# Two-layer graph attention network over 412500 edges with 86 edge relations

A Trainium2 kernel in raw Bass, and a series of changes to it. Each change is traced through the code, then its result is given.

Each of 128 partitions walks 3224 edges in 52 groups of 62 through four `g0` buffers. Groups 0 to 3 gather all 62 columns of feature rows by indirect DMA. Later groups gather only the first `KP` columns, and the last `PC` come from one-hot matmuls: VectorE builds `hot_e`, TensorE turns it, ScalarE copies it to `hot`, TensorE multiplies it with the `split` rows into `picked`, and VectorE reduces the products into `best` and then into `g0`. VectorE computes scores, a running maximum and scans, ScalarE takes exponentials and writes `r0`, and SyncE stores it; a second layer then builds a per-node table by matmul and repeats the edge walk. All engines are ordered by explicit semaphore counts.

## The inputs

The reference program's inputs, by name, type and shape:

~~~text
x: float32 [12500, 32]
src: int32 [412500]
dst: int32 [412500]
edge_type_86: int32 [412500]
L0_gnn_attn_w: float32 [64]
L1_gnn_weight: float32 [16, 32, 32]
L1_gnn_w_comp: float32 [86, 16]
L1_gnn_self_loop_weight: float32 [32, 32]
L1_gnn_A1_w: float32 [32, 32]
L1_gnn_A1_b: float32 [32]
L1_gnn_A2_w: float32 [32, 32]
L1_gnn_A2_b: float32 [32]
L1_gnn_rel_emb: float32 [86, 32]
~~~

## The kernel

This version passes the check below. Parts that the changes do not touch are left out, as marked.

~~~python
from contextlib import ExitStack
import concourse.bass as bass
from concourse import mybir
fp32 = mybir.dt.float32
bf16 = mybir.dt.bfloat16
u32 = mybir.dt.uint32
ALU = mybir.AluOpType
ACT = mybir.ActivationFunctionType
AX = mybir.AxisListType
P = 128
N, D, E = 12500, 32, 412500
RELS, BASES = 86, 16
J = 98
NP = P * J
K = 62
GROUPS = 52
T = K * GROUPS
EP = P * T
EB = 512
NEB = EP // EB
SB = 14
SH = SB // 2
# ... lines 23 to 25 left out
KT = T - GROUPS1 * K1
NB = 4
QUADS = GROUPS // NB
F0 = D + 2
W0 = D + 2
R8 = 16
RP = -(-RELS // R8)
SLOTS = RP * R8
X1 = R8
M1 = X1 + 2 * D
W1 = M1 + R8 * D
STORED = (RP - 1) * W1 + M1 + (RELS - (RP - 1) * R8) * D
CN = 3 * D + SLOTS
CHUNKS = 7
TB = 3
JQ = J // CHUNKS
WC = RELS * D + CN
PB = 512 // D
BIG = 1.0e38
FAR = 4.0e6
SLOPE = 0.01
EPS = 1e-5
FROM, PC = 4, 6
PG = GROUPS - FROM
KP = K - PC
NA = 112
PARTS_A = NP // NA
QA, IA = 8, 14
FT = D + 1
A1, A2, A3 = PARTS_A, PARTS_A + 7, PARTS_A + 11
TOPS = PARTS_A + 15
OHB = 3
FLOOR = 2.0 ** 100
PB0 = -(-PC // OHB)
HB = -(-PC // PB0)
CHUNKS0 = PC * QA
assert PARTS_A * NA == NP and QA * IA == NA and NA == 7 * 16 and TOPS < P and FT * IA <= 512
assert 2 * (GROUPS - NB + 1) == J and PB == R8 and GROUPS1 % 2 == 0 and 0 < KT < K1
assert E <= EP and T * (P - 1) < E and N <= NP and EP % EB == 0 and J % SB == 0
class Order:
    def __init__(self, engine, sem):
        self.engine, self.sem, self.count = engine, sem, 0
    def done(self, ins):
        ins.then_inc(self.sem, 1)
        self.count += 1
        self.engine.wait_ge(self.sem, self.count)
def build(nc, x, src, dst, etype, attn_w, weight, w_comp, self_w, a1_w, a1_b, a2_w, a2_b, rel_emb, out):
    def dram(name, shape, dt=fp32):
        return nc.dram_tensor(name, shape, dt, kind="Internal").ap()
    src_d = dram("src_padded", (EP, 1), u32)
    row_d = dram("row_of_edge", (EP, 1), u32)
    rel_d = dram("relation_in_row", (EP, 1), u32)
    dst_d = dram("dst_float", (EP, 1))
# ... lines 79 to 88 left out
    with ExitStack() as ctx:
        def sb(name, shape, dt=fp32):
            return ctx.enter_context(nc.sbuf_tensor(name, shape, dt))
        def sem(name):
            return ctx.enter_context(nc.semaphore(name))
# ... lines 94 to 104 left out
        ones3 = sb("ones", [3, P], bf16)
        identb = sb("identity_b", [P, P], bf16)
        basis = shared[0:BASES, WC + WC // 2:WC + WC // 2 + D * D]
        comp_t = sb("w_comp_t", [BASES, RELS])
# ... lines 109 to 123 left out
        last = sb("last_edge_index", [P, J], u32)
        idx = sb("edge_row_index", [P, NB, K], u32)
        one = sb("chunk_scalars", [P, 16])
        first_u = sb("first_dst_index", [P, 1], u32)
# ... lines 128 to 141 left out
        LOW = 25800
        AW = LOW + T
# ... lines 144 to 160 left out
        def take(shape, dt=None):
            v = view(place_at[0], shape, dt)
            n = 1
            for size in shape:
                n *= size
            place_at[0] += n
            return v
# ... lines 168 to 176 left out
        place_at[0] = 0
        g0_from_top = view(LOW - NB * K * F0, [NB, K, F0])
        g0 = [g0_from_top[:, NB - 1 - b, :, :] for b in range(NB)]
        feat0 = agg[:, :, :].rearrange("p j c -> p (j c)")[:, 0:J * F0].rearrange("p (j c) -> p j c", c=F0)
        r0 = take([K, W0])
# ... lines 182 to 194 left out
        split = [part.rearrange("p q (f i) -> p q f i", i=IA) for part in split]
        hot_e = take([PC, P // 2], bf16)
        hot = take([PC, P // 2], bf16)
        keys = [take([PG, PC // 2], bf16) for _ in range(4)]
        spare0 = h[:, :, :].rearrange("p j c -> p (j c)")
        half_a = NA // 2
        half_rows = [take([half_a, F0]), spare0[:, 0:half_a * F0].rearrange("p (a c) -> p a c", c=F0)]
        assert place_at[0] <= LOW - NB * K * F0
        best = spare0[:, 0:PC * QA * FT].rearrange("p (k q f) -> p k q f", q=QA, f=FT)
        src_p, m_p, t_p = (sdst_e[:, i * PG * PC:(i + 1) * PG * PC].rearrange("p (g k) -> p g k", k=PC).bitcast(u32)
                           for i in range(3))
        tops = sdst_e[:, 3 * PG * PC:3 * PG * PC + 4 * NA].rearrange("p (a n) -> p a n", n=NA)
        tb = view(0, [TB, RP, W1])
        place_at[0] = TB * RP * W1
# ... lines 209 to 226 left out
        ps = ctx.enter_context(nc.psum_tensor("ps", [P, 8, 512], fp32))
# ... lines 228 to 238 left out
        row_of_part = ps[:, 7, 6 * K + 3:6 * K + 3 + NA]
        picked = [ps[:, 4 + i, 0:FT * IA].rearrange("p (f i) -> p f i", i=IA) for i in range(OHB)]
        turned = [ps[:, 4 + i, :].rearrange("p (k e) -> p k e", e=P) for i in range(OHB)]
        zp = ps[:, 0:2, :].rearrange("p b c -> p (b c)")[:, 0:D * (K1 + 1)].rearrange("p (c k) -> p c k", k=K1 + 1)
        msp = zp
# ... lines 244 to 287 left out
        s_idx_first = sem("s_idx_first")
        s_idx0 = [sem(f"s_idx0_{i}") for i in range(NB)]
        s_g0 = [sem(f"s_g0_{i}") for i in range(NB)]
        s_g0_free = sem("s_g0_free")
# ... lines 292 to 356 left out
        STEP = 2 * TB
        ready = [0] + list(range(TB + 1, J - 1, STEP)) + [J]
        PARTS = len(ready) - 1
# ... lines 360 to 362 left out
        AHEAD = 2 * JQ
        ZEROED = 16 * (GROUPS + J // 2)
        INDEX, START = 10, 10
# ... lines 366 to 368 left out
        e_rest, n_rest = E - whole * T, N - whole * J
        def edges(ap, lo, hi):
            return ap[lo * T:hi * T].rearrange("(p t) -> p t", t=T)
        def nodes(ap, lo, hi):
            return ap[lo * J:hi * J, :].rearrange("(p j) c -> p j c", j=J)
        def flat(ap):
            return ap.rearrange("p c k -> p (c k)")
        def by_edge(ap):
            return ap[:, :, 1:].rearrange("p c k -> p k c")
        def spread(ap, shape):
            return ap.unsqueeze(len(ap.shape)).to_broadcast(shape)
        block = ctx.enter_context(nc.Block())
        @block.sync
        def _(sp):
            sp.wait_ge(s_set, 1)
            for lo, hi in cuts:
                sp.dma_start(xt[lo:hi, :, :], nodes(x, lo, hi)).then_inc(s_x, 16)
            sp.dma_start(xt[whole:P, 0:n_rest, :],
                         x[whole * J:N, :].rearrange("(p j) c -> p j c", p=1)).then_inc(s_x, 16)
# ... lines 388 to 390 left out
            def load_edges(tile, ap, landed):
                ap = ap.bitcast(u32)
                for lo, hi in cuts:
                    sp.dma_start(tile[lo:hi, :], edges(ap, lo, hi)).then_inc(landed, 16)
                sp.dma_start(tile[whole:P, 0:e_rest],
                             ap[whole * T:E].rearrange("(p t) -> p t", p=1)).then_inc(landed, 16)
# ... lines 397 to 462 left out
            for to, parts in ((wa, (middle, low, high)), (wb, (low, high, middle))):
                for i, part in enumerate(parts):
                    sp.dma_start(to[(i + 1) * D:(i + 2) * D, :], part[0:D, :]).then_inc(s_wplaced, 16)
            sp.wait_ge(s_src_d, 16)
            z1_h = z1_d.rearrange("(p k t) c -> p k (t c)", p=P, t=K // 2)
            r0_c = r0_d.rearrange("(p t) c -> p t c", t=T)
            def store0(b, g, turn):
                sp.wait_ge(s_r0, g + 1)
                sp.dma_start(r0_c[:, bass.ds(g * K, K), :], r0).then_inc(s_r0_d[b], 16)
                sp.wait_ge(s_r0_d[b], 16 * turn)
                sp.sem_inc(s_r0_free, 1)
                sp.dma_start(z1_h[:, bass.ds(g * 2, 2), :], zeros[:, :].unsqueeze(1).to_broadcast([P, 2, K * D // 2])) \
                    .then_inc(s_zero1_d, 16)
            t_j = table_d.rearrange("(p j r) c -> p j (r c)", j=J, r=RP)
            def clear_unused(g):
                sp.dma_start(t_j[:, bass.ds(g * 2, 2), STORED:RP * W1],
                             zeros[:, 0:RP * W1 - STORED].unsqueeze(1).to_broadcast([P, 2, RP * W1 - STORED])) \
                    .then_inc(s_zero1_d, 16)
            for it in range(0, QUADS - 1):
                for b in range(NB):
                    store0(b, NB * it + b, it + 1)
                    clear_unused(NB * it + b)
                    sp.dma_start(idx[:, b, :], src_c[:, bass.ds((NB * it + b + NB) * K, K)]).then_inc(s_idx0[b], 16)
            for b in range(NB):
                store0(b, GROUPS - NB + b, QUADS)
                if b == 0:
                    clear_unused(GROUPS - NB)
            for b in range(2):
                sp.wait_ge(s_g0[b], 16 * (K + KP * (QUADS - 1)))
                sp.dma_start(idx[:, b, 0:K1], row_c[:, b * K1:(b + 1) * K1]).then_inc(s_idx1[b], 16)
            def store_table(b, n):
                sp.wait_ge(s_ev_act, 6 * n + 12)
                sp.wait_ge(s_ev_dve, 3 * n + 6)
                sp.dma_start(t_j[:, bass.ds(n, 1), 0:STORED].rearrange("p a c -> p (a c)"),
                             tb[:, b, :, :].rearrange("p r c -> p (r c)")[:, 0:STORED]).then_inc(s_tb[b], 16)
# ... lines 498 to 512 left out
            def load1(at, k=K1):
                sp.dma_start(z1[:, 0:k, :], z1_c[:, bass.ds(at, k), :]).then_inc(s_z1, 16)
            def load_rel(b, at, k=K1):
                sp.dma_start(rel[:, b, 0:k], rel_c[:, bass.ds(at, k)]).then_inc(s_rel[b], 16)
            def store1(b, g, turn, k=K1):
                sp.wait_ge(s_r1, g + 1)
                sp.dma_start(r1_c[:, bass.ds(g * K1, k), :], r1[:, 0:k, :]).then_inc(s_r1_d[b], 16)
                sp.wait_ge(s_r1_d[b], 16 * turn)
                sp.sem_inc(s_r1_free, 1)
# ... lines 522 to 544 left out
            for q in range(J // JQ):
                sp.wait_ge(s_out, q + 1)
                at = slice(q * JQ, (q + 1) * JQ)
                for lo, hi in cuts:
                    sp.dma_start(nodes(out, lo, hi)[:, at, :], xt[lo:hi, at, :]).then_inc(s_out_d, 16)
                    stores += 1
                n = min(n_rest - q * JQ, JQ)
                if n > 0:
                    at = slice(q * JQ, q * JQ + n)
                    sp.dma_start(out[whole * J:N, :].rearrange("(p j) c -> p j c", p=1)[:, at, :],
                                 xt[whole:P, at, :]).then_inc(s_out_d, 16)
# ... lines 556 to 563 left out
        def _(pool):
            def gather(tile, table, index, done):
                pool.indirect_dma_start(tile, None, table, bass.IndirectOffsetOnAxis(ap=index, axis=0)) \
                    .then_inc(done, 16)
# ... lines 568 to 576 left out
            pool.wait_ge(s_feat0_d, 16)
            def first0(b, lo=0, hi=K):
                pool.wait_ge(s_idx_first, 1)
                for k in range(lo, hi):
                    gather(g0[b][:, k, :], feat0_d, idx[:, b, k:k + 1], s_g0[b])
            first0(0)
            first0(1)
# ... lines 584 to 596 left out
            def score_at_start(j):
                pool.indirect_dma_start(z0_d, bass.IndirectOffsetOnAxis(ap=scat[:, j:j + 1], axis=0),
                                        small[:, j:j + 1], None, bounds_check=EP - 1, oob_is_err=False) \
                    .then_inc(s_z0_d, 16)
# ... lines 601 to 607 left out
            for it in range(1, QUADS):
                for b in range(NB):
                    pool.wait_ge(s_idx0[b], 16 * it)
                    pool.wait_ge(s_g0_free, NB * it + b - 1)
                    pool.nop(nofuse=True)
                    for k in range(KP):
                        gather(g0[b][:, k, :], feat0_d, idx[:, b, k:k + 1], s_g0[b])
            def fix(rows, width, all_stored, groups, turn):
                pool.wait_ge(all_stored, groups + 1)
                gather(crow[:, 0:width], rows, cedge_u[:, 0:1], s_crow)
                pool.wait_ge(s_cfix, turn)
                pool.indirect_dma_start(rows, bass.IndirectOffsetOnAxis(ap=cedge_u[:, 0:1], axis=0),
                                        cfix[:, 0:width], None).then_inc(s_cfix_d, 16)
                pool.wait_ge(s_cfix_d, 16 * turn)
# ... lines 622 to 625 left out
            for j in range(J):
                for i in range(j + AHEAD, min(j + AHEAD + 1, J)):
                    gather(agg[:, i, :], r0_d, last[:, i:i + 1], s_agg0[part_of[i]])
                pool.wait_ge(s_ev_act, 6 * j + 12)
# ... lines 630 to 656 left out
        def _(act):
# ... lines 658 to 665 left out
            act.wait_ge(s_pool_init, 5)
            act.activation(identb[:, :], ident[:, :], ACT.Copy).then_inc(s_identb, 1)
            act.wait_ge(s_wps, 1)
            per = 5
            for q in range(0, D, per):
                n = min(per, D - q)
                act.activation(wall[0:D, 0:RELS * D].rearrange("i (r o) -> i o r", o=D)[:, q:q + n, :],
                               ps[0:D, q // per, 0:n * RELS].rearrange("i (o r) -> i o r", r=RELS),
# ... lines 674 to 678 left out
            act.wait_ge(s_wparts, 1)
            act.wait_ge(s_z0, 16)
            act.activation(z0p, z0, ACT.Copy).then_inc(s_z0p, 1)
            act.wait_ge(s_sde, 1)
            act.activation(sdp, sdst_e[:, 0:K], ACT.Copy).then_inc(s_sdp, 1)
            def soft0(g, u, more):
                b = u % 2
                act.wait_ge(s_d0, g + 1)
                if more:
                    act.activation(sdp, sdst_e[:, bass.ds((g + 1) * K, K)], ACT.Copy).then_inc(s_sdp, 1)
                act.wait_ge(s_r0_free, g + 1)
                act.activation(r0[:, :, D + 1], m0[:, b, 1:K + 1], ACT.Copy)
                act.activation(x0b, d0[:, K:2 * K], ACT.Exp).then_inc(s_x0, 1)
                act.activation(x0x[:, :, 1:K + 1], d0[:, 0:K].unsqueeze(1).to_broadcast([P, D, K]), ACT.Exp) \
                    .then_inc(s_x0x, 1)
                act.wait_ge(s_scan0, g + 1)
                act.activation(r0[:, :, 0:D + 1], by_edge(r0t), ACT.Copy).then_inc(s_r0, 1)
            def take_turned(n):
                for i in range(HB):
                    at = slice(PB0 * i, min(PB0 * i + PB0, PC))
                    act.wait_ge(s_turned, HB * n + i + 1)
                    act.activation(hot[0:TOPS, at, :], turned[i][0:TOPS, 0:at.stop - at.start, :], ACT.Copy) \
                        .then_inc(s_hot, 1)
            for g in range(GROUPS):
                if FROM <= g + 1 < GROUPS:
                    take_turned(g + 1 - FROM)
                soft0(g, g % NB, g < GROUPS - 1)
            act.wait_ge(s_cd, 1)
            act.activation(cd[0:D + 1, :], cd[0:D + 1, :], ACT.Exp).then_inc(s_cx, 1)
            act.wait_ge(s_ce, 1)
            act.activation(one[:, 9:11], one[:, 9:11], ACT.Exp).then_inc(s_cex, 1)
            def root(c):
                at = slice(ready[c], ready[c + 1])
                act.wait_ge(s_sqrt_in, 1 + c)
                act.activation(rstd[:, at], small[:, at], ACT.Sqrt).then_inc(s_sqrt, 1)
            root(0)
            act.sem_inc(s_ev_act, 6)
            def take_transposed(b):
                act.activation(hT[:, b, :], ps[:, 7, 0:2 * P], ACT.Copy).then_inc(s_hT, 1)
# ... lines 718 to 745 left out
            def relation(b, turn, k=K1):
                act.wait_ge(s_rel[b], 16 * turn)
                act.activation(relp[b][:, 0:k], rel[:, b, 0:k], ACT.Copy)
            def y_starts(g, k=K1, same=contx, y=zp):
                act.activation(same[:, :, 1:], cont[:, bass.ds(g * K1, k)].unsqueeze(1).to_broadcast([P, D, k]),
                               ACT.Copy)
                act.activation(y[:, :, 0], ylast[:, :], ACT.Copy)
                act.wait_ge(s_z1, 16 * (g + 1))
                act.activation(by_edge(y), z1[:, 0:k, :], ACT.Copy).then_inc(s_zp, 1)
            def edges1(g, b, turn, k=K1, scanned=r1t, k_next=K1, same=contx, y=zp):
                act.wait_ge(s_lg, g + 1)
                act.activation(th[:, 0:k], lg[:, 0:k], ACT.Tanh, scale=float(D) ** -0.5).then_inc(s_th, 1)
                act.wait_ge(s_r1_free, g + 1)
                act.activation(r1[:, 0:k, D:2 * D], g1[:, b, 0:k, X1 + D:M1], ACT.Copy).then_inc(s_self, 1)
                if turn is not None:
                    relation(1 - b, turn, k_next)
                act.wait_ge(s_scan1, g + 1)
                if turn is not None:
                    y_starts(g + 1, k_next, same, y)
                act.activation(r1[:, 0:k, 0:D], by_edge(scanned), ACT.Copy).then_inc(s_r1, 1)
# ... lines 766 to 773 left out
            edges1(GROUPS1, 0, None, KT, r1t_tail)
        @block.tensor
        def _(pe):
            pe.wait_ge(s_w, 160)
            pe.wait_ge(s_kblk, 1)
            bas = basis.rearrange("b (i o) -> b i o", o=D)
            for q in range(D):
                nc.tensor.matmul(ps[0:D, q // 5, q % 5 * RELS:(q % 5 + 1) * RELS], bas[:, :, q], comp_t[:, :],
                                 start=True, stop=True)
            nc.tensor.matmul(ps[0:D + 1, 6, 2 * RELS:3 * RELS], a1b[:, :], rel_t[:, :], start=True, stop=True) \
                .then_inc(s_wps, 1)
            pe.wait_ge(s_pool_init, 5)
            pe.wait_ge(s_wrel, 9)
            pe.wait_ge(s_identb, 1)
            pe.wait_ge(s_split, 1)
            for n in range(PG):
                pe.wait_ge(s_hot_e, n + 1)
                for k in range(PC):
                    ins = nc.tensor.matmul(turned[k // PB0][0:TOPS, k % PB0, :], hot_e[:, k, 0:TOPS], identb[:, :],
                                           start=True, stop=True)
                    if k % PB0 == PB0 - 1 or k == PC - 1:
                        ins.then_inc(s_turned, 1)
                pe.wait_ge(s_hot, HB * (n + 1))
                for k in range(PC):
                    for q in range(QA):
                        c = QA * k + q
                        if c >= OHB:
                            pe.wait_ge(s_best, CHUNKS0 * n + c - OHB + 1)
                        to = picked[c % OHB]
                        nc.tensor.matmul(to, hot[0:PARTS_A, k, :], split[0][0:PARTS_A, q, :, :], start=True, stop=False)
                        nc.tensor.matmul(to, hot[0:PARTS_A, k, :], split[1][0:PARTS_A, q, :, :], start=False, stop=False)
                        nc.tensor.matmul(to, hot[0:TOPS, k, :], split[2][0:TOPS, q, :, :], start=False, stop=True) \
                            .then_inc(s_picked, 1)
            pe.wait_ge(s_cin, 1)
            for i in range(3):
                ins = nc.tensor.transpose(ps[0:D + 1, 0, i * P:(i + 1) * P], cin[:, i, :], ident[:, :])
            ins.then_inc(s_ct, 1)
            pe.wait_ge(s_cback, 1)
            nc.tensor.transpose(ps[:, 1, 0:D + 1], cn[0:D + 1, :], ident[0:D + 1, 0:D + 1])
            nc.tensor.transpose(ps[:, 1, D + 1:2 * D + 2], cy[0:D + 1, :], ident[0:D + 1, 0:D + 1]) \
                .then_inc(s_cb, 1)
            pe.wait_ge(s_h1, 1)
            pe.wait_ge(s_identb, 1)
            pe.wait_ge(s_wplaced, 9 * 16)
            def transpose_slot(n):
                parts = hsp[:, bass.ds(n, 1), :].rearrange("p a c -> p (a c)")
                for i in range(2):
                    ins = nc.tensor.matmul(ps[:, 7, i * P:(i + 1) * P], parts[:, i * P:(i + 1) * P], identb[:, :],
                                           start=True, stop=True)
                ins.then_inc(s_tp, 1)
            transpose_slot(0)
            pe.nop(nofuse=True).then_inc(s_pnode, 1)
            def slot(n, b):
                pe.wait_ge(s_hT, n + 1)
                pe.nop(nofuse=True)
                transpose_slot(n + 1)
                for q in range(6):
                    if q % 2 == 0:
                        pe.wait_ge(s_ev_act, 6 * n + q // 2 + 1)
                    else:
                        pe.wait_ge(s_ev_dve, 3 * n + q // 2 + 1)
                    wide = min(PB, RELS - q * PB) * D
                    at = slice(q * 512, q * 512 + wide)
                    nc.tensor.matmul(ps[:, q, 0:wide], hT[:, b, 0:P], wa[:, at], start=True, stop=False)
                    nc.tensor.matmul(ps[:, q, 0:wide], hT[:, b, P:2 * P], wb[:, at], start=False, stop=True) \
                        .then_inc(s_pbank, 1)
                pe.wait_ge(s_ev_act, 6 * n + 6)
                at = slice(RELS * D, WC)
                nc.tensor.matmul(ps[:, 6, 0:CN], hT[:, b, 0:P], wa[:, at], start=True, stop=False)
                nc.tensor.matmul(ps[:, 6, 0:CN], hT[:, b, P:2 * P], wb[:, at], start=False, stop=False)
                nc.tensor.matmul(ps[:, 6, 0:CN], ones3[:, :], wbias[:, :], start=False, stop=True) \
                    .then_inc(s_pnode, 1)
            for c in range(PARTS):
                pe.wait_ge(s_h1, c + 1)
                count = cols[c + 1] - cols[c]
                for it in range(0, count // TB):
                    for u in range(TB):
                        slot(cols[c] + TB * it + u, u)
                for u in range(count % TB):
                    slot(cols[c] + count // TB * TB + u, u)
            pe.wait_ge(s_cin, 2)
            for i in range(2):
                ins = nc.tensor.transpose(ps[0:D, 0, i * P:(i + 1) * P], cin[:, i, 0:D], ident[:, :])
            ins.then_inc(s_ct, 1)
            pe.wait_ge(s_cback, 2)
            nc.tensor.transpose(ps[:, 1, 0:D], cn1[0:D, :], ident[0:D, 0:D]).then_inc(s_cb, 1)
        @block.vector
        def _(v):
# ... lines 862 to 879 left out
            roots = [0]
            def layer_norm(at, count, xc, sq, to):
                sm, wide = small[:, at], [P, count, D]
                done(v.tensor_reduce(sm, xt[:, at, :], AX.X, ALU.add))
# ... lines 884 to 890 left out
                done(v.reciprocal(sm, rstd[:, at]))
                return v.scalar_tensor_tensor(out=to, in0=xc, scalar=0.0, in1=spread(sm, wide), op0=ALU.max,
                                              op1=ALU.mult)
            v.wait_ge(s_x, 5 * 16)
# ... lines 895 to 909 left out
            v.wait_ge(s_src_in, 4 * 16)
            v.tensor_copy(idx[:, :, :].rearrange("p b k -> p (b k)"), srci[:, 0:NB * K]).then_inc(s_idx_first, 1)
            def weighted(half):
                w = wattn[:, half * D:(half + 1) * D].unsqueeze(1).to_broadcast([P, J, D])
                done(v.tensor_tensor(sq0, h0, w, ALU.mult))
# ... lines 915 to 932 left out
            v.tensor_copy(first_u[:, :], dsti[:, 0:1])
            done(v.tensor_scalar(kcnt[:, :], kcnt[:, :], float(NEB - 1), None, ALU.min))
            v.tensor_copy(kblk[:, :], kcnt[:, :]).then_inc(s_kblk, 1)
            v.wait_ge(s_dstf, 1)
# ... lines 937 to 944 left out
            for q in range(J // SH):
                v.wait_ge(s_blk[q % 2], 16 * SH * (q // 2 + 1))
                at, half = slice(q * SH, (q + 1) * SH), q % 2 * SH
                v.tensor_tensor(le, blocks[:, half:half + SH, :], spread(nidp[:, at], [P, SH, EB]), ALU.is_le) \
                    .then_inc(s_blk_used, 1)
# ... lines 950 to 954 left out
            def starts(at):
                done(v.tensor_tensor(nonempty[:, at], start[:, at], end[:, at], ALU.is_lt))
                done(v.tensor_scalar(kcnt[:, at], nonempty[:, at], -FAR, FAR, ALU.mult, ALU.add))
                v.tensor_tensor(scat[:, at], start[:, at], kcnt[:, at], ALU.add).then_inc(s_nodeidx, 1)
            done(v.tensor_copy(start[:, 1:J], end[:, 0:J - 1]))
            starts(slice(1, J))
            v.wait_ge(s_start, 16)
            done(v.tensor_scalar(last[:, :], end[:, :], -1.0, 0.0, ALU.add, ALU.max))
            starts(slice(0, 1))
            v.wait_ge(s_w, 160)
            v.wait_ge(s_wrel, 9)
# ... lines 966 to 971 left out
            v.wait_ge(s_pool_init, 7)
            pf, at1, at2, at3, ge1, ge2, ge3, ge4, c1, c2, c3, call = (pcol[:, i:i + 1] for i in range(12))
            v.tensor_scalar(tops[:, 0, :].bitcast(u32), row_of_part_u[:, :], 4, None, ALU.logical_shift_right)
            v.tensor_scalar(tops[:, 1, :].bitcast(u32), row_of_part_u[:, :], 2, None, ALU.logical_shift_right)
            v.tensor_scalar(tops[:, 2, :].bitcast(u32), row_of_part_u[:, :], 3, None, ALU.bitwise_and)
            done(v.tensor_copy(pf, part_u[:, :]))
            done(v.tensor_scalar(tops[:, 1, :].bitcast(u32), tops[:, 1, :].bitcast(u32), 3, None, ALU.bitwise_and))
            for i, (to, first) in enumerate(((ge1, A1), (ge2, A2), (ge3, A3), (ge4, TOPS))):
                v.tensor_scalar(to, pf, float(first), None, ALU.is_ge)
                if i < 3:
                    v.tensor_scalar((at1, at2, at3)[i], pf, -float(first), None, ALU.add)
                    done(v.tensor_copy(tops[:, 3, :], tops[:, i, :].bitcast(u32)))
                    done(v.tensor_copy(tops[:, i, :], tops[:, 3, :]))
            v.tensor_copy(row_of_part, row_of_part_u[:, :]).then_inc(s_v, 1)
            order.count += 1
            v.wait_ge(s_v, order.count)
            for to, lo, hi in ((c1, ge1, ge2), (c2, ge2, ge3), (c3, ge3, ge4), (call, ge1, ge4)):
                done(v.tensor_tensor(to, lo, hi, ALU.subtract))
                done(v.tensor_scalar(to, to, FLOOR, None, ALU.mult))
            for i, (at, c) in enumerate(((at1, c1), (at2, c2), (at3, c3))):
                done(v.tensor_scalar(tops[:, i, :], tops[:, i, :], at, None, ALU.is_equal))
                done(v.tensor_scalar(tops[:, i, :], tops[:, i, :], c, None, ALU.mult))
            done(v.tensor_tensor(tops[:, 0, :], tops[:, 0, :], tops[:, 1, :], ALU.add))
            done(v.tensor_tensor(tops[:, 0, :], tops[:, 0, :], tops[:, 2, :], ALU.add))
            done(v.tensor_scalar(tops[:, 0, :], tops[:, 0, :], call, None, ALU.subtract))
            done(v.tensor_copy(split[2][96:P, :, :, :], tops[96:P, 0, :].rearrange("p (q i) -> p q i", i=IA)
                               .unsqueeze(2).to_broadcast([P - 96, QA, FT, IA])))
            v.wait_ge(s_cols_in, 16)
            done(v.tensor_scalar(m_p, src_p, 4, None, ALU.logical_shift_right))
            done(v.tensor_scalar(t_p, m_p, 9363.0, None, ALU.mult))
            done(v.tensor_scalar(t_p, t_p, 16, None, ALU.logical_shift_right))
            v.tensor_copy(keys[0], t_p)
            v.scalar_tensor_tensor(out=keys[1], in0=t_p, scalar=-7.0, in1=m_p, op0=ALU.mult, op1=ALU.add) \
                .then_inc(s_v, 1)
            order.count += 1
            v.wait_ge(s_v, order.count)
            v.tensor_scalar(t_p, src_p, 2, None, ALU.logical_shift_right)
# ... lines 1009 to 1012 left out
            v.wait_ge(s_rows_in, 32)
            rows = [half_rows[i][0:PARTS_A, :, :].rearrange("p (q i) c -> p q c i", i=IA) for i in range(2)]
            for part in range(3):
                for i in range(2):
                    at = slice(i * QA // 2, (i + 1) * QA // 2)
                    to = split[part][0:PARTS_A, at, :, :]
                    v.tensor_copy(to[:, :, 0:D, :], rows[i][:, :, 0:D, :])
                    done(v.tensor_copy(to[:, :, D, :], rows[i][:, :, D + 1, :]))
                    if part < 2:
                        v.tensor_tensor(rows[i][:, :, 0:D, :], rows[i][:, :, 0:D, :], to[:, :, 0:D, :], ALU.subtract)
                        done(v.tensor_tensor(rows[i][:, :, D + 1, :], rows[i][:, :, D + 1, :], to[:, :, D, :],
                                             ALU.subtract))
            v.memset(pcol[:, 0:1], 0.0).then_inc(s_split, 1)
            v.wait_ge(s_z0p, 1)
            v.wait_ge(s_y0init, 16)
            v.wait_ge(s_nodeidx, 2)
            v.tensor_tensor_scan(sdst_e[:, 0:T], cont[:, :], z0p, y0init, ALU.mult, ALU.add).then_inc(s_sde, 1)
            v.wait_ge(s_sde, 1)
            v.wait_ge(s_sdp, 1)
            v.memset(m0[:, 1, K:K + 1], -BIG).then_inc(s_g0_free, 2)
            v.memset(x0x[:, :, 0:1], 0.0)
            v.memset(r0t[:, :, K:K + 1], 0.0).then_inc(s_r0_free, 1)
            v.wait_ge(s_r0_free, 1)
            def one_hot(n):
                for key, lo, hi in zip(keys, (0, A1, A2, A3), (A1, A2, A3, TOPS)):
                    ins = v.tensor_tensor(hot_e[:, :, lo:hi], spread(key[:, n, :], [P, PC, hi - lo]),
                                          row_of_part[:, 0:hi - lo].unsqueeze(1).to_broadcast([P, PC, hi - lo]),
                                          ALU.is_equal)
                ins.then_inc(s_hot_e, 1)
            def pick(n, lo, hi):
                for k in range(lo, hi):
                    for q in range(QA):
                        c = QA * k + q
                        v.wait_ge(s_picked, CHUNKS0 * n + c + 1)
                        v.tensor_reduce(best[:, k, q, :], picked[c % OHB], AX.X, ALU.max).then_inc(s_best, 1)
            def found_to(n, to):
                v.wait_ge(s_best, CHUNKS0 * (n + 1))
                found = best.rearrange("p k q f -> p k f q")
                v.tensor_reduce(to[:, :, 0:D], found[:, :, 0:D, :], AX.X, ALU.max)
                done(v.tensor_reduce(to[:, :, D + 1], found[:, :, D, :], AX.X, ALU.max))
            for g in range(GROUPS):
                b, u, it = g % 2, g % NB, g // NB
                ahead = FROM <= g + 1 < GROUPS
                done(v.tensor_scalar(neg0p, cont[:, g * K:(g + 1) * K], BIG, -BIG, ALU.mult, ALU.add))
                v.tensor_copy(neg0, neg0p)
                v.tensor_copy(b0t[:, :, 0], r0t[:, 0:D, K])
                v.tensor_copy(den[:, 0:1], r0t[:, D, K:K + 1])
                v.wait_ge(s_sdp, g + 1)
                v.wait_ge(s_g0[u], 16 * (K + KP * it))
                if g >= FROM:
                    pick(g - FROM, PC // 2, PC)
                    found_to(g - FROM, g0[u][:, KP:K, :])
                if ahead:
                    one_hot(g + 1 - FROM)
                done(v.tensor_tensor(e0, g0[u][:, :, D + 1], sdp, ALU.add))
                done(v.tensor_scalar(slope0, e0, SLOPE, None, ALU.mult))
                done(v.tensor_tensor(el0, slope0, e0, ALU.max))
                v.tensor_copy(m0[:, b, 0:1], m0[:, 1 - b, K:K + 1])
                done(v.tensor_tensor_scan(m0[:, b, 1:K + 1], neg0p, el0, m0[:, 1 - b, K:K + 1], ALU.add, ALU.max))
                v.tensor_tensor(d0[:, K:2 * K], el0, m0[:, b, 1:K + 1], ALU.subtract)
                done(v.tensor_tensor(tm0, m0[:, b, 0:K], neg0, ALU.add))
                v.tensor_tensor(d0[:, 0:K], tm0, m0[:, b, 1:K + 1], ALU.subtract).then_inc(s_d0, 1)
                v.wait_ge(s_x0, g + 1)
                v.tensor_copy(den[:, 1:K + 1], x0b)
                v.tensor_tensor(by_edge(b0t), g0[u][:, :, 0:D], spread(x0b, [P, K, D]), ALU.mult) \
                    .then_inc(s_g0_free, 1)
                v.wait_ge(s_g0_free, g + 3)
                v.wait_ge(s_x0x, g + 1)
                v.tensor_tensor_scan(r0t[:, D, :], x0x[:, 0, :], den, 0.0, ALU.mult, ALU.add)
                v.tensor_tensor_scan(flat(r0t[:, 0:D, :]), flat(x0x), flat(b0t), 0.0, ALU.mult, ALU.add) \
                    .then_inc(s_scan0, 1)
                v.wait_ge(s_scan0, g + 1)
                if ahead:
                    pick(g + 1 - FROM, 0, PC // 2)
                v.wait_ge(s_r0, g + 1)
            F, C = D + 1, P - 1
            v.tensor_copy(cin[:, 0, :], r0t[:, :, K])
            v.tensor_copy(cin[:, 1, :], m0[:, 1, K:K + 1].to_broadcast([P, F]))
            v.tensor_scalar(cin[:, 2, :], thr.to_broadcast([P, F]), BIG, -BIG, ALU.mult, ALU.add).then_inc(s_cin, 1)
            v.tensor_scalar(cneg, cont[:, 0:1], BIG, -BIG, ALU.mult, ALU.add)
            v.memset(cd[0:F, :], 0.0)
            v.memset(cy[0:F, 0:1], -BIG)
            v.memset(cn[0:F, 0:1], 0.0)
            v.wait_ge(s_ct, 1)
            done(v.tensor_copy(ct[0:F, :], ps[0:F, 0, 0:3 * P]))
            sums, maxs, negs = (ct[0:F, i * P:i * P + C] for i in range(3))
            done(v.tensor_tensor_scan(cy[0:F, 1:P], negs, maxs, -BIG, ALU.add, ALU.max))
            done(v.tensor_tensor(cf[0:F, 0:C], cy[0:F, 0:C], negs, ALU.add))
            v.tensor_tensor(cd[0:F, 0:C], cf[0:F, 0:C], cy[0:F, 1:P], ALU.subtract)
            v.tensor_tensor(cd[0:F, P:P + C], maxs, cy[0:F, 1:P], ALU.subtract).then_inc(s_cd, 1)
            v.wait_ge(s_cx, 1)
            done(v.tensor_tensor(cf[0:F, 0:C], sums, cd[0:F, P:P + C], ALU.mult))
            v.tensor_tensor_scan(cn[0:F, 1:P], cd[0:F, 0:C], cf[0:F, 0:C], 0.0, ALU.mult, ALU.add) \
# ... lines 1106 to 1120 left out
            def finish(q):
                at, count = slice(ready[q], ready[q + 1]), ready[q + 1] - ready[q]
                wide = [P, count, D]
                xc, sq = centered[:, 0:count, :], squares[:, 0:count, :]
# ... lines 1125 to 1131 left out
                def place(first, copies, part):
                    return v.tensor_copy(blocks8[:, :, first:first + copies, :],
                                         part.unsqueeze(2).to_broadcast([P, count, copies, D]))
# ... lines 1135 to 1143 left out
            def slot(n, b):
                v.wait_ge(s_tb_free, n + 1)
                for q in (1, 3, 5):
                    wide = min(PB, RELS - q * PB) * D
                    v.wait_ge(s_pbank, 6 * n + q + 1)
                    v.tensor_copy(tb[:, b, q, M1:M1 + wide], ps[:, q, 0:wide]).then_inc(s_ev_dve, 1)
# ... lines 1150 to 1214 left out
            for q in range(J // JQ):
                at = slice(q * JQ, (q + 1) * JQ)
                v.wait_ge(s_agg1[q], 16 * JQ)
                total = sums1[:, at, 0:D]
# ... lines 1219 to 1222 left out
INPUTS = ["x", "src", "dst", "edge_type_86", "L0_gnn_attn_w", "L1_gnn_weight", "L1_gnn_w_comp",
          "L1_gnn_self_loop_weight", "L1_gnn_A1_w", "L1_gnn_A1_b", "L1_gnn_A2_w", "L1_gnn_A2_b", "L1_gnn_rel_emb"]
def kernel(**inputs):
# ... lines 1226 to 1230 left out
    for name in INPUTS:
        a = np.ascontiguousarray(inputs[name])
        arrays[f"in_{name}"] = a
        args.append(nc.dram_tensor(f"in_{name}", a.shape, mybir.dt.from_np(a.dtype), kind="ExternalInput").ap())
    args.append(nc.dram_tensor("out_0", (N, D), fp32, kind="ExternalOutput").ap())
# ... lines 1236 to 1239 left out
~~~

## The check

Each version is built for the chip and then run in the instruction-level simulator with its race detector on. The run must end, and the outputs must be finite and agree with the reference within bounds. A version can fail by a data race (a PSUM bank conflict among them), a semaphore race, a deadlock, NaN or inf, wrong values, a read of memory that it has not written, or a refusal by the build. The simulator fills memory that was never written with NaN and refuses most reads of bytes that still belong to an earlier tile.

## Change 1, to the kernel above

~~~diff
--- before.py
+++ after.py
@@ -1039,13 +1039,12 @@
                                           row_of_part[:, 0:hi - lo].unsqueeze(1).to_broadcast([P, PC, hi - lo]),
                                           ALU.is_equal)
                 ins.then_inc(s_hot_e, 1)
-            def pick(n, lo, hi):
-                for k in range(lo, hi):
+            def pick(n, to):
+                for k in range(PC):
                     for q in range(QA):
                         c = QA * k + q
                         v.wait_ge(s_picked, CHUNKS0 * n + c + 1)
                         v.tensor_reduce(best[:, k, q, :], picked[c % OHB], AX.X, ALU.max).then_inc(s_best, 1)
-            def found_to(n, to):
                 v.wait_ge(s_best, CHUNKS0 * (n + 1))
                 found = best.rearrange("p k q f -> p k f q")
                 v.tensor_reduce(to[:, :, 0:D], found[:, :, 0:D, :], AX.X, ALU.max)
@@ -1053,17 +1052,14 @@
             for g in range(GROUPS):
                 b, u, it = g % 2, g % NB, g // NB
                 ahead = FROM <= g + 1 < GROUPS
+                if ahead:
+                    one_hot(g + 1 - FROM)
                 done(v.tensor_scalar(neg0p, cont[:, g * K:(g + 1) * K], BIG, -BIG, ALU.mult, ALU.add))
                 v.tensor_copy(neg0, neg0p)
                 v.tensor_copy(b0t[:, :, 0], r0t[:, 0:D, K])
                 v.tensor_copy(den[:, 0:1], r0t[:, D, K:K + 1])
                 v.wait_ge(s_sdp, g + 1)
                 v.wait_ge(s_g0[u], 16 * (K + KP * it))
-                if g >= FROM:
-                    pick(g - FROM, PC // 2, PC)
-                    found_to(g - FROM, g0[u][:, KP:K, :])
-                if ahead:
-                    one_hot(g + 1 - FROM)
                 done(v.tensor_tensor(e0, g0[u][:, :, D + 1], sdp, ALU.add))
                 done(v.tensor_scalar(slope0, e0, SLOPE, None, ALU.mult))
                 done(v.tensor_tensor(el0, slope0, e0, ALU.max))
@@ -1083,7 +1079,7 @@
                     .then_inc(s_scan0, 1)
                 v.wait_ge(s_scan0, g + 1)
                 if ahead:
-                    pick(g + 1 - FROM, 0, PC // 2)
+                    pick(g + 1 - FROM, g0[(g + 1) % NB][:, KP:K, :])
                 v.wait_ge(s_r0, g + 1)
             F, C = D + 1, P - 1
             v.tensor_copy(cin[:, 0, :], r0t[:, :, K])
~~~

This change runs all of `pick` and the final reductions for the next group at the end of each iteration, and moves `one_hot` to its start. Two things are to be checked: whether every read of `picked` precedes the next `turned` matmuls into the same banks, and whether columns KP:K of `g0[(g + 1) % NB]` have no pending reader or gather when they are written.

`turned` and `picked` share PSUM banks 4 to 6. TensorE writes `turned` for n only after `pe.wait_ge(s_hot_e, n + 1)`, which `one_hot(n)` supplies. On VectorE `one_hot(n)` follows `pick(n - 1, ...)`, whose `s_best` wait needs all 48n reductions, so every read of `picked` has completed. ScalarE runs `take_turned(g + 1 - FROM)` ahead of `soft0(g)`, so `hot` does not wait for VectorE's closing `pick`. The earlier `one_hot` reads `row_of_part` in bank 7 after `s_r0` reached g; from there until `s_d0` reaches g + 1 ScalarE touches only `turned` and `hot`.

Buffer `(g + 1) % NB` last served group g - 3. Its readers, the `e0` add and the `b0t` multiply, are VectorE's own, and the `s_g0_free` wait of that iteration covered the multiply. The 62 gathers of its first filling were awaited by the count 16 * 62 = 992. Every later gather runs `for k in range(KP)`, columns 0 to 55, so a gather in flight for group g + 1 never touches columns 56 to 61.

Verdict: it passes the check.

Result: the version passed the check.

## Change 2, on top of change 1

~~~diff
--- before.py
+++ after.py
@@ -1040,11 +1040,15 @@
                                           ALU.is_equal)
                 ins.then_inc(s_hot_e, 1)
             def pick(n, to):
+                g = FROM + n
                 for k in range(PC):
+                    if k == PC // 2:
+                        v.wait_ge(s_g0[g % NB], 16 * (K + KP * (g // NB - 1) + KP // 2))
                     for q in range(QA):
                         c = QA * k + q
                         v.wait_ge(s_picked, CHUNKS0 * n + c + 1)
                         v.tensor_reduce(best[:, k, q, :], picked[c % OHB], AX.X, ALU.max).then_inc(s_best, 1)
+            def found_to(n, to):
                 v.wait_ge(s_best, CHUNKS0 * (n + 1))
                 found = best.rearrange("p k q f -> p k f q")
                 v.tensor_reduce(to[:, :, 0:D], found[:, :, 0:D, :], AX.X, ALU.max)
~~~

This change adds a wait on a partial `s_g0` count halfway through `pick` and puts the final reductions under a separate `found_to`. Two things are to be checked: whether the `s_g0` count awaited in `pick` is reached without needing later VectorE work, and whether columns KP:K of each `g0` buffer receive their group's rows from `best` before `e0` reads them.

For n = 0, `g` is 4, the buffer is `g0[0]` and the awaited count is 16 * (62 + 0 + 28) = 1440. The first filling left 992. GpSimd's loop at `it = 1`, `b = 0` needs `s_g0_free` >= 3, which the initial 2 and group 0 provide, and then issues 56 gathers with no wait between them. The count therefore passes 1440 on its way to 1888 with no later VectorE work.

All 56 gathers can be in flight on one semaphore. The Trainium skill, page "DMA: Bandwidth & Descriptors", states that 16 engines each post their own increment and that a later DMA's increments can fill an earlier one's count. Any mixture of 448 increments meets the wait, so 1440 names no particular 28 gathers: a semaphore race. The reductions behind it read `picked`, not `g0`, so this wait alone would not harm a chip.

A second fault is that the loop calls only `pick`; `found_to` is never called and columns `KP:K` keep old rows. Group 4's `e0` meets that an iteration later.

Verdict: it fails with a semaphore race.

Result: the version failed with a semaphore race.

~~~text
SemaphoreRace: DVE (I-39409) waits for semaphore $143 s_g0_0 >= 1440, which can be met by Pool (I-3607) (incremented it to 1008), Pool (I-3610) (incremented it to 1024), Pool (I-3613) (incremented it to 1040), Pool (I-3616) (incremented it to 1056), Pool (I-3619) (incremented it to 1072), Pool (I-3622) (incremented it to 1088), Pool (I-3625) (incremented it to 1104), Pool (I-3628) (incremented it to 1120), Pool (I-3631) (incremented it to 1136), Pool (I-3634) (incremented it to 1152), Pool (I-3637) (incremented it to 1168), Pool (I-3640) (incremented it to 1184), Pool (I-3643) (incremented it to 1200), Pool (I-3646) (incremented it to 1216), Pool (I-3649) (incremented it to 1232), Pool (I-3652) (incremented it to 1248), Pool (I-3655) (incremented it to 1264), Pool (I-3658) (incremented it to 1280), Pool (I-3661) (incremented it to 1296), Pool (I-3664) (incremented it to 1312), Pool (I-3667) (incremented it to 1328), Pool (I-3670) (incremented it to 1344), Pool (I-3673) (incremented it to 1360), Pool (I-3676) (incremented it to 1376), Pool (I-3679) (incremented it to 1392), Pool (I-3682) (incremented it to 1408), Pool (I-3685) (incremented it to 1424), Pool (I-3688) (incremented it to 1440) and also by Pool (I-3691) (incremented it to 1456), Pool (I-3694) (incremented it to 1472), [cut]
~~~

## Change 3, on top of change 1

~~~diff
--- before.py
+++ after.py
@@ -45,7 +45,7 @@
 FAR = 4.0e6
 SLOPE = 0.01
 EPS = 1e-5
-FROM, PC = 4, 6
+FROM, PC = 4, 4
 PG = GROUPS - FROM
 KP = K - PC
 NA = 112
@@ -1040,7 +1040,10 @@
                                           ALU.is_equal)
                 ins.then_inc(s_hot_e, 1)
             def pick(n, to):
+                g = FROM + n
                 for k in range(PC):
+                    if k == PC // 2:
+                        v.wait_ge(s_g0[g % NB], 16 * (K + KP * (g // NB - 1) + KP // 2))
                     for q in range(QA):
                         c = QA * k + q
                         v.wait_ge(s_picked, CHUNKS0 * n + c + 1)
~~~

This change sets PC to 4 and makes `pick` wait, halfway through its columns, for part of the coming group's gathers on `s_g0`. Two things are to be checked: whether the partial `s_g0` count is a well-defined point that the gathers reach while VectorE waits, and whether `s_turned` and `s_hot` counts agree across TensorE and ScalarE at the new HB.

With `PC` = 4, `KP` is 58 and `KP // 2` is 29. At n = 0 `pick` waits on `s_g0[0]` for 16 * (62 + 0 + 29) = 1456. The first filling contributed 992. GpSimd then issues 58 gathers into `g0[0]` behind `s_g0_free` >= 3, which group 0 already supplied, with no wait among them; their total brings the count to 1920. The value 1456 is therefore reached while VectorE waits.

Each gather adds 16 in single steps as its engines finish, and no line orders one gather's completion before another's. The 464 increments above 992 may come from any of the 58 gathers, later ones included, so the threshold falls inside one unordered batch. That wait is a semaphore race. A chip would not be harmed: `pick` reads `picked` and `best`, writes columns 58 to 61, and `e0` still waits for the full count.

The other counts agree. `PB0` and `HB` are both 2, TensorE raises `s_turned` at k = 1 and k = 3, and `take_turned` raises `s_hot` twice.

Verdict: it fails with a semaphore race.

Result: the version failed with a semaphore race.

~~~text
SemaphoreRace: DVE (I-36417) waits for semaphore $143 s_g0_0 >= 1456, which can be met by Pool (I-3607) (incremented it to 1008), Pool (I-3610) (incremented it to 1024), Pool (I-3613) (incremented it to 1040), Pool (I-3616) (incremented it to 1056), Pool (I-3619) (incremented it to 1072), Pool (I-3622) (incremented it to 1088), Pool (I-3625) (incremented it to 1104), Pool (I-3628) (incremented it to 1120), Pool (I-3631) (incremented it to 1136), Pool (I-3634) (incremented it to 1152), Pool (I-3637) (incremented it to 1168), Pool (I-3640) (incremented it to 1184), Pool (I-3643) (incremented it to 1200), Pool (I-3646) (incremented it to 1216), Pool (I-3649) (incremented it to 1232), Pool (I-3652) (incremented it to 1248), Pool (I-3655) (incremented it to 1264), Pool (I-3658) (incremented it to 1280), Pool (I-3661) (incremented it to 1296), Pool (I-3664) (incremented it to 1312), Pool (I-3667) (incremented it to 1328), Pool (I-3670) (incremented it to 1344), Pool (I-3673) (incremented it to 1360), Pool (I-3676) (incremented it to 1376), Pool (I-3679) (incremented it to 1392), Pool (I-3682) (incremented it to 1408), Pool (I-3685) (incremented it to 1424), Pool (I-3688) (incremented it to 1440), Pool (I-3691) (incremented it to 1456) and also by Pool (I-3688) (incremented it to 1440), [cut]
~~~

## Change 4, on top of change 1

~~~diff
--- before.py
+++ after.py
@@ -45,7 +45,7 @@
 FAR = 4.0e6
 SLOPE = 0.01
 EPS = 1e-5
-FROM, PC = 4, 6
+FROM, PC = 4, 4
 PG = GROUPS - FROM
 KP = K - PC
 NA = 112
@@ -789,11 +789,11 @@
             for n in range(PG):
                 pe.wait_ge(s_hot_e, n + 1)
                 for k in range(PC):
-                    ins = nc.tensor.matmul(turned[k // PB0][0:TOPS, k % PB0, :], hot_e[:, k, 0:TOPS], identb[:, :],
+                    ins = nc.tensor.matmul(turned[k // 4][0:TOPS, k % 4, :], hot_e[:, k, 0:TOPS], identb[:, :],
                                            start=True, stop=True)
-                    if k % PB0 == PB0 - 1 or k == PC - 1:
+                    if k % 4 == 3 or k == PC - 1:
                         ins.then_inc(s_turned, 1)
-                pe.wait_ge(s_hot, HB * (n + 1))
+                pe.wait_ge(s_hot, OHB * (n + 1))
                 for k in range(PC):
                     for q in range(QA):
                         c = QA * k + q
~~~

This change sets PC to 4 and has TensorE group `turned` by four columns and wait for OHB `s_hot` increments per group, leaving `take_turned` on PB0 and HB. Two things are to be checked: whether `s_turned` and `s_hot` receive as many increments per group as their waits expect, and whether `take_turned` reads each column from the `turned` position where TensorE wrote it.

With `PC` = 4, `PB0` = 2 and `HB` = 2. In TensorE's loop `if k % 4 == 3 or k == PC - 1:` is true only at k = 3, so `s_turned` gains 1 per group. `take_turned` waits for `HB * n + i + 1`, that is 1 and then 2 at n = 0, and raises `s_hot` once per copy, at most 2 per group. TensorE waits for `OHB * (n + 1)` = 3.

In ScalarE's iteration g = 3, `take_turned(0)` passes at `s_turned` = 1, raises `s_hot` to 1 and parks for `s_turned` >= 2. TensorE's next increment of `s_turned` lies behind its own wait for `s_hot` >= 3, which stands at 1. `soft0(3)` is behind `take_turned(0)`, so VectorE parks at `v.wait_ge(s_x0, g + 1)` for 4 and SyncE at `s_r0` >= 4. The circle is closed.

The positions disagree too: TensorE puts columns 2 and 3 in `turned[0]`, while the second copy reads `turned[1]`. That copy is never reached, because its `s_turned` wait never ends.

Verdict: it deadlocks.

Result: the version deadlocked.

~~~text
DeadlockException: Deadlock detected!
simulate(): machine quiescent with 54 timeline(s) still parked — deadlock:
  core 0 I-150: parked on SemWait { wait: SyncWait { sync_type: semaphore, id: 162, ant_name: Some("s_r0"), wait_mode: sem_ge_imm, wait_value: Some(4), wait_reg: None }, receive_overhead_ns: 0 }
  core 0 I-23234: parked on SemWait { wait: SyncWait { sync_type: semaphore, id: 155, ant_name: Some("s_turned"), wait_mode: sem_ge_imm, wait_value: Some(2), wait_reg: None }, receive_overhead_ns: 8 }
  core 0 I-23236: parked on DeviceAcquire { device: Engine { engine: Activation, component: WAIT_STAGE }, role: OTHER, parts: DeviceParts { mask: 65535, mode: 0 } }
  core 0 I-23238: parked on DeviceAcquire { device: Engine { engine: Activation, component: WAIT_STAGE }, role: OTHER, parts: DeviceParts { mask: 65535, mode: 0 } }
[cut]
~~~
